# A change to a kernel

A Trainium2 kernel in raw Bass. Each change is traced through the code before it is run; then its result is given, and at the end why.

## The inputs

From the reference program:

~~~python
kernel_name = 'mk_gnn_preln_d2_gnn_r8_d3d61d'
~~~

The reference program's inputs, by name, type and shape:

~~~text
x: float32 [1250, 1024]
src: int32 [20000]
dst: int32 [20000]
edge_weight: float32 [20000]
L0_gnn_wenc: float32 [500, 1024]
L0_gnn_benc: float32 [500]
L0_gnn_wdec: float32 [1024, 500]
L0_gnn_bdec: float32 [1024]
L0_gnn_conv_weight: float32 [500, 500]
L0_gnn_lin_weight: float32 [500, 500]
L1_gnn_W: float32 [1024, 1024]
L1_gnn_b: float32 [1024]
~~~

## The kernel

This version passes the check below. Parts that the changes do not touch are left out, as marked.

~~~python
from contextlib import ExitStack
import concourse.bass as bass
from concourse import mybir
ALU = mybir.AluOpType
ACT = mybir.ActivationFunctionType
AX = mybir.AxisListType.X
F32 = mybir.dt.float32
F32R = mybir.dt.float32r
F16 = mybir.dt.float16
BF16 = mybir.dt.bfloat16
I32 = mybir.dt.int32
N = 1250
E = 20000
DIM = 1024
EMB = 500
PB = 125
NB = 10
FB = 4
KB = 8
NG = 5
GN = 250
# ... lines 22 to 29 left out
HW = NWIN // 2 + 1
# ... lines 31 to 33 left out
GSCALE = 1024.0
MAGIC = 12582912.0
CH = E // PB
NT = 1264
# ... lines 38 to 43 left out
R1 = 5984
RA = R1 + 13120
A_SLOT = 10016
RC = RA + NG * A_SLOT
RH = RC + 25024
H_SLOT = 8000
RW = RH + NG * H_SLOT
RZ = RW + 32000
Z_SLOT = 16000
RN = RZ + 2 * Z_SLOT
RX = RN + 4064
RG = RW + NB * 4096
RB = RG + NB * 4096
REND = 225152
QUART = 8192
UNIT = 2016
RFREE = R1 + 7 * QUART
# ... lines 61 to 65 left out
    def __init__(self, sem, events, by=1):
        self.sem = sem
        self.by = by
        self.events = list(events)
        self.values = {e: (i + 1) * by for i, e in enumerate(self.events)}
        self.n = 0
    def at(self, *event):
        return self.sem, self.values[event]
    def up(self, *event):
        assert self.events[self.n] == event, (self.events[self.n], event)
        self.n += 1
        return self.sem, self.by
class Steps:
    def __init__(self, sem):
        self.sem = sem
        self.n = 0
    def up(self):
        self.n += 1
        return self.sem, 1
    def now(self):
        return self.sem, self.n
def f32(ap):
    return ap.bitcast(F32)
def build(nc, x, src, dst, ew, dst_s, sd_rows, w_rows, wenc, benc, conv, lin, wdec, W, b, out):
    ctx = ExitStack()
    def sem(name):
        return ctx.enter_context(nc.semaphore(name))
    def signal(name, events, by=1):
        return Signal(sem(name), events, by)
    def at(name, offset, shape, dt):
        return nc.alloc_sbuf_tensor_at(name, shape, dt, offset=SBUF0 + offset)
# ... lines 97 to 115 left out
    stats = small("stats", [128, NB, 2, 6], F32, 4)
    mv = small("mv", [128, NB, 2], F32, 4)
    col = {name: small(name, [128, NB], F32, 4) for name in
# ... lines 119 to 135 left out
    CT = at("CT", RH - NB * 2 * NT, [128, NB, NT], F16)
# ... lines 137 to 139 left out
    hlo, hhi = ([h_all[:, g, i] for g in range(NG)] for i in range(2))
# ... lines 141 to 167 left out
    lnlo = at("lnlo", RZ + Z_SLOT, [128, FB, EMB], F32R)
    lnhi = at("lnhi", RZ + Z_SLOT + 8000, [128, FB, EMB], F32R)
    h2hi = at("h2hi", RW, [128, NB, EMB], F32R)
    h2lo = at("h2lo", RW + 20000, [128, NB, EMB], F32R)
# ... lines 172 to 190 stand in the diff
    RQ = RFREE + 3 * UNIT
    raw_at = {"B11": R1, "B22": R1 + QUART, "B12": R1 + 2 * QUART, "B21": R1 + 3 * QUART, "S1": R1 + 4 * QUART,
              "S6": R1 + 5 * QUART, "S7": R1 + 6 * QUART}
    B32 = {name: at(f"{name}_32", o, [128, 4, 512], F32) for name, o in raw_at.items()}
# ... lines 195 to 218 left out
    ps_all = ctx.enter_context(nc.psum_tensor("ps", [128, 8, 512], F32))
    ps = [ps_all[:, i, :] for i in range(8)]
# ... lines 221 to 238 left out
    assert [i for h in hots for i in h] == list(range(NBATCH))
    turn_at = {2: 2, 3: 2, 4: 6, 5: 7, 6: 9, 7: 10, 8: 13, 9: 14}
# ... lines 241 to 247 stand in the diff
    before8 = {item: SEQ[n - 8] if n >= 8 else None for n, item in enumerate(SEQ)}
    def turn_bank(k, h):
        return 5 - h if k in (1, 3, 5) else 6 + h
    AGGS = ((0, 1), (2,), (3, 4))
    agg_of = [p for p, gs in enumerate(AGGS) for _ in gs]
    def agg_bank(p, fo):
        return (p * FB + fo) % 6
    def agg_put(g, fo):
        n0 = GN * (g - AGGS[agg_of[g]][0])
        return ps[agg_bank(agg_of[g], fo)][0:PB, n0:n0 + GN]
    A_CUT = (5, 5, 8, 5, 5)
    def A_part(g, q):
        return slice(A_CUT[g], NB) if q else slice(0, A_CUT[g])
    def A_hi(g, q):
        return Ahi_mid[q][:, :, :] if g == 2 else Ahi[:, g - AGGS[agg_of[g]][0], A_part(g, q), :]
    A_FIRST = [(g, q) for q in (0, 1) for g in AGGS[0]]
# ... lines 264 to 271 stand in the diff
    KC = [(k, c) for k in range(NB) for c in range(2)]
    d_d5 = signal("d_d5", [()], 16)
# ... lines 274 to 281 left out
    d_wd = signal("d_wd", [()], 16)
    d_c = signal("d_c", one(NB + 1), 16)
    d_ct = signal("d_ct", one(NB), 16)
    d_x1 = [signal(f"d_x1_{k}", [("x",), ("away",), ("biased",)], 16) for k in range(NB)]
# ... lines 286 to 311 left out
    def whi_ok(f, h):
        return whi_p.at(f, h) if (f, h) in whi_p.values else whi_a.at(f, 0)
    wlo_ok = signal("wlo_ok", one(FB))
# ... lines 315 to 321 stand in the diff
    parts_ok = signal("parts_ok", [()])
    got_sum = signal("got_sum", [()])
    flag_ok = signal("flag_ok", [()])
    hot_ok = signal("hot_ok", one(NBATCH))
# ... lines 326 to 328 left out
    cvlo_ok = signal("cvlo_ok", one(2))
    lnhi_ok = signal("lnhi_ok", [()])
    lnlo_ok = signal("lnlo_ok", [()])
    conv_done = signal("conv_done", one(NB))
# ... lines 333 to 360 stand in the diff
    glo_v = signal("glo_v", [(NB - 1, c) for c in range(2)])
    u_done = signal("u_done", [e[1:] for e in SEQ if e[0] == "u"])
    u_put = signal("u_put", [e[1:] for e in SEQ if e[0] == "u"])
    bias_ok = signal("bias_ok", one(NB))
# ... lines 365 to 367 left out
    W_SEQ = [e[1:] for e in SEQ if e[0] == "w"]
# ... lines 369 to 391 left out
    vs, As, gs = Steps(sem("vector_step")), Steps(sem("scalar_step")), Steps(sem("general_step"))
    def sync(q):
# ... lines 394 to 434 left out
        for k in range(NB):
            q.wait_ge(*diagC.at(k))
# ... lines 437 to 443 stand in the diff
        q.dma_start(bb[0:PB, :], b.to_broadcast([PB, DIM])).then_inc(*d_bb.up())
        q.wait_ge(*va_ok.at(NB - 1))
# ... lines 446 to 452 left out
        with q.If(general > 0):
            for k in range(NB):
# ... lines 455 to 461 stand in the diff
            q.dma_start(B32[name][:, :, :], W[int(name[1]) - 1, int(name[2]) - 1]).then_inc(*load.up())
        for k in range(NB):
            q.wait_ge(*bias_ok.at(k))
            q.dma_start(x1_d[k], x1[0:PB, k, :]).then_inc(*d_x1[k].up("away"))
# ... lines 466 to 471 left out
        for k in range(NB):
            q.wait_ge(*d_x1[k].at("away"))
            q.dma_start(x1b[0:PB, k, :], x1_d[k]).then_inc(*d_x1[k].up("biased"))
        for u in range(NG):
            for m, half, c in FINAL:
                k, cs = 2 * u + half, slice(512 * c, 512 * c + 512)
# ... lines 478 to 491 left out
    def gpsimd(p):
# ... lines 493 to 508 left out
        for f, h in whi_p.events:
            ks = slice(4 * h, 4 * h + 4)
            p.wait_ge(*d_we[f].at())
            p.tensor_copy(wehi[f][:, ks, :], we32[f][:, ks, :]).then_inc(*whi_p.up(f, h))
# ... lines 513 to 516 left out
        with p.If(general > 0):
# ... lines 518 to 520 left out
            p.iota(gi_d[0:PB, :], [[1, N]], base=0, channel_multiplier=0, allow_small_or_imprecise_dtypes=True
                   ).then_inc(*g_made.up(0))
# ... lines 523 to 540 stand in the diff
            one_of, other, op = {5: ((0, 0), (0, 1), ALU.add), 2: ((1, 0), (1, 1), ALU.add), 1: ((0, 0), (1, 1), ALU.add),
                                 6: ((1, 0), (0, 0), ALU.subtract), 7: ((0, 1), (1, 1), ALU.subtract)}[m]
            if u:
                p.wait_ge(*w_done.at(u - 1, m))
            p.tensor_tensor(S32[m][:, :, :], quarter(u, *one_of), quarter(u, *other), op).then_inc(*S_ok.up(u, m))
        def row_lo(u, m):
            i = {3: 0, 4: 1}.get(m)
            of = S32[m][:, :, :] if i is None else quarter(u, i, i)
            o_ap = Slo[m][:, :, :] if i is None else Ulo[u][:, 4 * i:4 * i + 4, i * PB:i * PB + PB]
            p.wait_ge(*Shi_ok.at(u, m))
            p.tensor_tensor(o_ap, of, f32(Shi[W_SEQ.index((u, m)) % 6][:, :, :]), ALU.subtract).then_inc(*Slo_ok.up(u, m))
# ... lines 552 to 571 left out
    def scalar(a):
# ... lines 573 to 594 left out
        def z_relu(k, h):
            kw = dict(scale=col["rstd"][0:PB, k:k + 1], bias=col["nb"][0:PB, k:k + 1])
            part = xn[k % NXN][0:PB, 512 * h:512 * h + 512]
            a.wait_ge(*norm_ok.at(norm_of[k]))
            a.activation(part, part, ACT.Relu, **kw).then_inc(*relu_a.up(k, h))
# ... lines 600 to 607 left out
        def enc_sigmoid(s):
            g, f = SLOTS[s][1:]
            a.wait_ge(*enc_done.at(g, f))
# ... lines 611 to 618 stand in the diff
            bank = 3 + u % 3
            v = ps[bank][0:PB, 0:500].rearrange("p (w x l a) -> p x a w l", w=WD, x=2, l=WD, a=NB)
            g, d0 = divmod(u * 25, GN)
# ... lines 622 to 625 left out
        def conv_evac_hi(k):
            a.wait_ge(*conv_done.at(k))
            a.activation(h2hi[0:PB, k, :], ps[(NE + k) % 3][0:PB, 0:EMB], ACT.Copy).then_inc(*h2hi_ok.up(k))
# ... lines 629 to 636 left out
        for s, slot in enumerate(SLOTS):
# ... lines 638 to 652 left out
            half = (len(done) + 1) // 2
# ... lines 654 to 681 left out
            if s in (17, 18):
                js = slice(2 * s - 34, 2 * s - 32)
                a.wait_ge(*d_cv.at())
                a.activation(cvhi[:, js, :], cv32[:, js, :], ACT.Copy).then_inc(*cvhi_ok.up(s - 17))
            if s == 19:
                a.wait_ge(*d_lin.at())
                a.activation(lnhi[:, :, :], ln32[:, :, :], ACT.Copy).then_inc(*lnhi_ok.up())
            if slot[0] == "conv":
                conv_evac_hi(slot[1])
        def split_A(g, q):
# ... lines 692 to 694 left out
                a.wait_ge(*conv_done.at(NB - 1))
            if g > 2:
# ... lines 697 to 706 stand in the diff
                a.wait_ge(*deg_a.at(k - 2))
            a.activation(vjunk[0:PB, :], C[0:PB, k, :], ACT.Copy, accum_out=col["deg"][0:PB, k:k + 1]
# ... lines 709 to 711 left out
        for k in range(0, NB, 2):
            degree(k)
# ... lines 714 to 745 stand in the diff
            a.activation(U_all[:, us[0]:us[-1] + 1, k, :],
                         ps[bank8["u", p, k]][:, 0:len(us) * GN].rearrange("p (g n) -> p g n", n=GN), ACT.Copy
                         ).then_inc(*u_put.up(p, k))
        def W_hi(m):
# ... lines 750 to 753 left out
            if ORDER.index(m) < 5:
                for k in range(2 * ORDER.index(m), 2 * ORDER.index(m) + 2):
                    a.wait_ge(*d_x1[k].at("away"))
            a.activation(Bhi[m][:, :, :], B32[B_OF[m]][:, :, :], ACT.Copy).then_inc(*Bhi_ok.up(m))
        def row_hi(u, m):
# ... lines 759 to 761 left out
            if m in (3, 4):
                i = m - 3
                a.wait_ge(*u_put.at(u // 2, KB - 1))
                of = U32[u][:, 4 * i:4 * i + 4, i * PB:i * PB + PB]
            else:
                a.wait_ge(*S_ok.at(u, m))
                of = S32[m][:, :, :]
# ... lines 769 to 789 left out
        for i in range(2):
            cs = slice(256 * i, 256 * i + 256)
            a.wait_ge(*half_ok.at(i))
            a.dma_start(out[k * PB + 120:(k + 1) * PB, cs], x1b[120:PB, k, cs]).then_inc(*d_side.up(i))
    def vector(v):
# ... lines 795 to 816 left out
        def with_eps(c0, c1, scale=1.0):
            return v.tensor_scalar(col["ve"][0:PB, c0:c1], mv[0:PB, c0:c1, 1], scale, EPS, ALU.mult, ALU.add)
        def norm_step(n):
            c0, c1 = NORMS[n]
            cs = slice(c0, c1)
# ... lines 822 to 854 left out
        def z_lo(k, hs=(0, 1)):
            g, i = divmod(k, 2)
            for h in hs:
                o_ap = zlo[g % 2][:, 4 * h:4 * h + 4, i * PB:i * PB + PB]
# ... lines 859 to 896 left out
        def edge_keys():
            src_i = sdw[0:HW, :, 0, :]
            K = [k[0:HW] for k in kf]
# ... lines 900 to 920 left out
            v.tensor_reduce(got[0:HW, :], K[5].rearrange("p a e -> p (a e)"), AX, ALU.add).then_inc(*key_ok.up("got"))
        def edge_weights():
            K = [k[0:HW] for k in kf]
# ... lines 924 to 927 left out
            v.tensor_tensor(K[0], ww[0:HW], kb[0:HW, 2], ALU.subtract).then_inc(*vs.up())
            v.wait_ge(*vs.now())
            v.tensor_copy(kb[0:HW, 3], K[0]).then_inc(*vs.up())
            v.wait_ge(*vs.now())
# ... lines 932 to 939 stand in the diff
        norm_stats(1)
        norm_step(0)
# ... lines 942 to 1001 left out
        with v.If(general > 0):
# ... lines 1003 to 1022 left out
            for k in range(NB):
# ... lines 1024 to 1048 left out
                for half in range(2):
# ... lines 1050 to 1053 left out
                    v.tensor_copy(g_clt[0:PB, 5 * half:5 * half + 5, :], view[:, 0:5, :]).then_inc(*g_take.up(k, f"turn{half}"))
# ... lines 1055 to 1062 left out
            last_lo()
        def split_A(g, q):
# ... lines 1065 to 1074 stand in the diff
            v.wait_ge(*diagC.at(k))
            v.tensor_reduce(col["deg"][0:PB, k:k + 1], C[0:PB, k, :], AX, ALU.add).then_inc(*deg_v.up(k))
        y, t, t2, deg = (col[name][0:PB, :] for name in ("ry", "rt", "rt2", "dr"))
        v.wait_ge(*deg_a.at(NB - 2))
        v.wait_ge(*deg_v.at(NB - 1))
        v.tensor_tensor(deg, col["deg"][0:PB, :], col["degx"][0:PB, :], ALU.add).then_inc(*dr_ok.up())
        v.wait_ge(*sq_ok.at())
        v.reciprocal(y, col["sq"][0:PB, :]).then_inc(*vs.up())
        v.wait_ge(*vs.now())
        v.tensor_tensor(t, y, y, ALU.mult).then_inc(*vs.up())
        v.wait_ge(*vs.now())
        v.tensor_tensor(t2, t, deg, ALU.mult).then_inc(*vs.up())
        v.wait_ge(*vs.now())
        v.tensor_scalar(t, t2, -0.5, 1.5, ALU.mult, ALU.add).then_inc(*vs.up())
        v.wait_ge(*vs.now())
        v.tensor_tensor(col["dinv"][0:PB, :], t, y, ALU.mult).then_inc(*dinv_ok.up())
# ... lines 1091 to 1100 stand in the diff
                for k in range(3 * fo, min(NB, 3 * fo + 3)):
                    if k:
# ... lines 1103 to 1112 stand in the diff
            v.tensor_scalar(col["dr"][0:PB, :], col["dinv"][0:PB, :], GSCALE, None, ALU.mult).then_inc(*gs.up())
            for j in range(3):
                v.wait_ge(*gs.now())
                ins = v.tensor_copy(dq[0:PB, :, j], col["dr"][0:PB, :])
                if j < 2:
                    ins.then_inc(*gs.up())
                    v.wait_ge(*gs.now())
                    v.tensor_tensor(col["dr"][0:PB, :], col["dr"][0:PB, :], dq[0:PB, :, j], ALU.subtract).then_inc(*gs.up())
# ... lines 1121 to 1126 left out
            v.tensor_scalar(col["vx"][0:PB, :], col["dr"][0:PB, :], 1.0 / GSCALE, None, ALU.mult).then_inc(*gs.up())
            v.wait_ge(*gs.now())
        v.wait_ge(*va_ok.at(NB - 1))
        v.tensor_tensor(col["vx"][0:PB, :], col["va"][0:PB, :], col["vx"][0:PB, :], ALU.add).then_inc(*vs.up())
# ... lines 1131 to 1149 stand in the diff
            if n == 1:
                v.tensor_tensor(t, y, y, ALU.mult).then_inc(*vs.up())
            if n == 2:
                v.tensor_tensor(t2, t, var, ALU.mult).then_inc(*vs.up())
            if n == 3:
                v.tensor_scalar(t, t2, -0.5, 1.5, ALU.mult, ALU.add).then_inc(*vs.up())
# ... lines 1156 to 1193 stand in the diff
        v.wait_ge(*dsc_ready)
        for k in range(NB):
            v.wait_ge(*(glo_p.at(k, 1) if k < NB - 1 else glo_v.at(k, 1)))
            v.scalar_tensor_tensor(x1[0:PB, k, :], bb[0:PB, :], col["vb"][0:PB, k:k + 1], x1[0:PB, k, :], ALU.mult, ALU.add
                                   ).then_inc(*bias_ok.up(k))
        v.tensor_scalar(col["dr"][0:PB, :], col["dsc"][0:PB, :], -1.0, None, ALU.mult).then_inc(*vs.up())
        minus_ready = vs.now()
        def W_sum(m, o, one_of, other, op):
            v.tensor_tensor(B32[o][:, :, :], B32[one_of][:, :, :], B32[other][:, :, :], op).then_inc(*Bsum_ok.up(m))
# ... lines 1203 to 1241 left out
    def tensor(t):
        def mm(o_ap, lhsT, rhs, start, stop):
            return t.matmul(o_ap, lhsT, rhs, start=start, stop=stop)
# ... lines 1245 to 1268 left out
        def enc(s, ws):
            g, f = SLOTS[s][1:]
            i = g % 2
            o_ap = slot_bank(s)[0:PB, 0:GN]
# ... lines 1273 to 1325 left out
        def conv_block(s, ws):
# ... lines 1327 to 1332 left out
            for j in range(FB):
                L, H = hlo[g][0:PB, j, n0:n0 + PB], hhi[g][0:PB, j, n0:n0 + PB]
# ... lines 1335 to 1348 left out
        def adj_window(w):
# ... lines 1350 to 1357 left out
            S, bank = s_hot[r][:, q, :, g], ps[3 + u % 3]
# ... lines 1359 to 1407 left out
        def count_again():
# ... lines 1409 to 1412 left out
            for k in range(NB):
# ... lines 1414 to 1433 left out
                for half in range(2):
# ... lines 1435 to 1437 left out
                    ins.then_inc(*g_sums.up(k, f"turn{half}"))
        def agg_sums(step, fo):
            n = len(AGGS[step])
            return ps[agg_bank(step, fo)][0:PB, 0:n * GN].rearrange("p (g n) -> p g n", n=GN)
# ... lines 1442 to 1448 stand in the diff
                t.wait_ge(*A_put.at(NU - 1))
            o_ap, fs = agg_sums(step, fo), slice(fo * PB, fo * PB + PB)
# ... lines 1451 to 1453 left out
            for j in range(FB):
                H, L = h_all[0:PB, gs, 1, j, :], h_all[0:PB, gs, 0, j, :]
# ... lines 1456 to 1460 left out
        def agg_edges(step, fo):
            o_ap, fs = agg_sums(step, fo), slice(fo * PB, fo * PB + PB)
            g0, last = AGGS[step][0], AGGS[step][-1]
            for k in range(NB):
                hi, lo = h2hi[0:PB, k, fs], h2lo[0:PB, k, fs]
                H = Ahi_mid[k // 8][0:PB, k % 8:k % 8 + 1, :] if step == 1 else Ahi[0:PB, :, k, :]
                L = A_lo[0:PB, g0:last + 1, k * GN:(k + 1) * GN]
# ... lines 1468 to 1481 left out
        def degrees_extra():
            t.wait_ge(*g_dq.at())
            for k in range(NB):
                i = k % 2
                t.wait_ge(*clt_in[i].at("v", k))
                for d in range(NB):
# ... lines 1488 to 1518 stand in the diff
        def u_mm(k, bank, p, d):
            us = PAIRS[p]
            o_ap, ct = bank[:, 0:len(us) * GN], CT[0:PB, d, us[0] * GN:(us[-1] + 1) * GN]
            ks = slice(k * 128, (k + 1) * 128)
# ... lines 1523 to 1525 left out
            if p == 0:
                t.wait_ge(*(glo_p.at(d, 1) if d < NB - 1 else glo_v.at(d, 1)))
# ... lines 1528 to 1540 left out
        def u_group(p, extra):
# ... lines 1542 to 1552 left out
            for k in range(KB):
                bank = bank_of(("u", p, k))
# ... lines 1555 to 1559 left out
        def w_product(u, m):
            o_ap = bank_of(("w", u, m))[0:PB, 0:512]
            H = Shi[W_SEQ.index((u, m)) % 6]
            i = {3: 0, 4: 1}.get(m)
            L = Slo[m] if i is None else Ulo[u][:, 4 * i:4 * i + 4, i * PB:i * PB + PB]
# ... lines 1565 to 1577 left out
        def last_product(u, m):
            H, L = Shi[W_SEQ.index((u, m)) % 6], Slo[m]
# ... lines 1580 to 1584 left out
            for i, done in enumerate((half_done, w_done)):
                cs, bank = slice(256 * i, 256 * i + 256), banks[i]
# ... lines 1587 to 1629 left out
def _layout(x, src, dst, edge_weight, L0_gnn_wenc, L0_gnn_benc, L0_gnn_wdec, L0_gnn_bdec, L0_gnn_conv_weight,
            L0_gnn_lin_weight, L1_gnn_W, L1_gnn_b):
    import numpy as np
    x, src, dst, ew, wenc, benc, wdec, bdec, conv, lin, W, b = (np.asarray(a) for a in (
# ... lines 1634 to 1642 left out
    wd = np.zeros((128, FB, DIM), wdec.dtype)
    wd[:PB] = wdec.T.reshape(FB, PB, DIM).transpose(1, 0, 2)
    wd[PB, 0] = bdec
    laid = {
# ... lines 1647 to 1650 left out
        "w_rows": windows(ew, 0),
        "wenc": wenc.reshape(FB, PB, KB, 128).transpose(0, 3, 2, 1),
# ... lines 1653 to 1659 stand in the diff
    return {name: np.ascontiguousarray(laid[name]) for name in _INS}
def kernel(**inputs):
# ... lines 1662 to 1673 left out
~~~

## The check

Each version is built for the chip and then run in the instruction-level simulator with its race detector on. The run must end, and the outputs must be finite and agree with the reference within bounds. A version can fail by a data race, a semaphore race, a deadlock, NaN or inf, wrong values, a read of memory that it has not written, or a refusal by the build. The simulator fills memory that was never written with NaN and refuses most reads of bytes that still belong to an earlier tile.

## Change 1, to the kernel above

~~~diff
--- before.py
+++ after.py
@@ -172,19 +172,27 @@
     Ahi = at("Ahi", RX, [128, 2, NB, GN], F32R)
     Ahi_mid = [at("Ahi_mid_0", RZ + 8000, [128, 8, GN], F32R), at("Ahi_mid_1", RN, [128, 2, GN], F32R)]
     assert RN + 2000 <= RX
-    oulo = [at("oulo_0", R1, [128, FB, GN], F32R)] + hlo[:NG - 1]
-    ouhi = [at("ouhi_0", R1 + 4000, [128, FB, GN], F32R)] + hhi[:NG - 1]
-    wd32 = at("wd32", RA, [128, FB, DIM], F32)
-    wdlo = at("wdlo", RA, [128, FB, DIM], F32R)
-    wdhi = [at(f"wdhi_{j}", o, [128, DIM], F32R) for j, o in enumerate(
-        [RA + 16384 + j * 4096 for j in range(3)] + [RH + 4 * H_SLOT])]
-    assert 16384 + 3 * 4096 <= 3 * A_SLOT
+    ou = [at(f"ou_{g}", RH + g * H_SLOT, [128, FB, GN], F32) for g in range(NG)]
+    oulo = [at(f"oulo_{g}", RH + g * H_SLOT, [128, FB, GN], F32R) for g in range(NG)]
+    oS = [at(f"oS_{g}", RH + g * H_SLOT + 4000, [128, 4, 2, PB], F32) for g in range(NG)]
+    oSlo = [at(f"oSlo_{g}", RH + g * H_SLOT + 4000, [128, 4, 2, PB], F32R) for g in range(NG)]
+    ohi = [at(f"ohi_{g}", RG + g * 8192, [128, 7, 2, PB], F32R) for g in range(NG)]
+    V = [at(f"V_{i}", RA + 40960 + i * 2048, [128, 512], F32) for i in range(2)]
+    V5 = [at(f"V5_{i}", RA + 45056 + i * 2048, [128, 512], F32) for i in range(2)]
+    assert RG + 7000 <= RZ + Z_SLOT and RA + 49152 <= RH - NB * 2 * NT
+    wd32 = at("wd32", RA, [128, 4, 2, 512], F32)
+    D_AT = {1: RA, 5: RA + 4096, 2: RA + 8192, 3: RA + 12288, 7: RA + 16384, 6: RA + 20480, 4: RA + 24576}
+    DHI_AT = {1: R1, 2: R1 + 4096, 6: R1 + 8192, 5: RA + 28672, 7: RA + 32768, 3: RA + 36864, 4: RB + 4096}
+    D32 = {1: wd32[:, 0], 5: wd32[:, 1], 2: wd32[:, 2], 3: wd32[:, 3]}
+    D32.update({m: at(f"D32_{m}", D_AT[m], [128, 2, 512], F32)[:, :, :] for m in (7, 6, 4)})
+    Dlo = {m: at(f"Dlo_{m}", o, [128, 2, 512], F32R) for m, o in D_AT.items()}
+    Dhi = {m: at(f"Dhi_{m}", o, [128, 2, 512], F32R) for m, o in DHI_AT.items()}
+    assert RA + 28672 <= RA + 3 * A_SLOT and RA + 40960 <= RFREE and R1 + 12288 <= RA
     x1 = at("x1", RW, [128, NB, DIM], F32)
     ghi = [at(f"ghi_{i}", RG + i * 4096, [128, DIM], F16) for i in range(NB)]
     glo = [at(f"glo_{i}", RG + i * 4096 + 2048, [128, DIM], F16) for i in range(NB)]
     bb = at("bb", RB, [128, DIM], F32)
-    t32o = [RB + 4096, RB + 6144, R1 + 8192, R1 + 10240]
-    t32 = [at(f"t32_{i}", t32o[i], [128, 512], F32) for i in range(4)]
+    t32 = [at(f"t32_{i}", RH + i * 2048, [128, 512], F32) for i in range(3)]
     U_all = at("U_all", RH, [128, NG, KB, GN], F32)
     U_lo = at("U_lo", RH, [128, NG, KB, GN], F32R)
     U32, Ulo = ([a[:, u] for u in range(NG)] for a in (U_all, U_lo))
@@ -241,7 +249,12 @@
     V_SUMS = (0, 1, 2, 4, 7)
     def windows_of(i):
         return range(i * BATCH, min(NWIN, (i + 1) * BATCH))
-    WD_AT = ((0, 1), (2,), (3,), ())
+    D_ORDER = (1, 6, 2, 5, 3, 7, 4)
+    D_OP = {1: 0, 2: 1, 4: 2, 5: 3, 6: 4, 7: 5, 3: 6}
+    D_BANKS = (7, 0, 1, 6, 2, 3, 4, 5)
+    D_READ = {1: "x11a", 6: "V", 2: "x11b", 5: "V5", 3: "x12", 7: "x22", 4: "x21b"}
+    def op_part(m):
+        return 0 if D_OP[m] < 2 else min(D_OP[m], 3) - 1
     PAIRS = ((0, 1), (2, 3), (4,))
     SEQ = [("u", p, k) for p in range(len(PAIRS)) for k in range(KB)] + [("w", u, m) for u in range(NG) for m in ORDER]
     bank8 = {item: (2 + n) % 8 for n, item in enumerate(SEQ)}
@@ -264,8 +277,16 @@
     AGG = [(p, fo, gs, [(2, fo)] if p == 0 and fo < 2 else
             [(g, fo) for g in AGGS[2]] if p == 1 and fo < 2 else [])
            for p, gs in enumerate(AGGS) for fo in range(FB)]
-    def dec_bank(k, c):
-        return (2 * k + c) % 6
+    def dec_bank(g, m):
+        return D_BANKS[(7 * g + D_ORDER.index(m)) % 8]
+    def op_view(g, i, quarters, sums):
+        return (quarters[g][0:PB, 0:FB, 0:PB], quarters[g][0:PB, 2:FB, PB:2 * PB], sums[g][0:PB])[i]
+    def op_of(g, i):
+        return op_view(g, i, ou, oS)
+    def op_low(g, i):
+        return op_view(g, i, oulo, oSlo)
+    def op_high(g, i):
+        return (ohi[g][0:PB, 0:2].rearrange("p a j n -> p (a j) n"), ohi[g][0:PB, 2], ohi[g][0:PB, 3:7])[i]
     def one(n):
         return [(i,) for i in range(n)]
     GF = [(g, f) for g in range(NG) for f in range(FB)]
@@ -315,7 +336,6 @@
     enc_done = signal("enc_done", GF)
     hhi_ok = signal("hhi_ok", GF)
     hlo_ok = signal("hlo_ok", GF)
-    one_row = signal("one_row", one(4))
     key_ok = signal("key_ok", [("s",), ("key",), ("got",), ("w",)])
     key_turn = signal("key_turn", one(2))
     edge_ok = signal("edge_ok", [()])
@@ -333,28 +353,38 @@
     h2hi_ok = signal("h2hi_ok", one(NB))
     h2lo_ok = signal("h2lo_ok", one(NB))
     settled = signal("settled", [()])
-    one_row0 = signal("one_row0", [()])
     diagC = signal("diagC", one(NB))
     A_PARTS = [(g, q) for gs in AGGS for q in (0, 1) for g in gs]
     ahi_ok = signal("ahi_ok", A_PARTS)
     alo_ok = signal("alo_ok", A_PARTS)
     agg_done = signal("agg_done", [(p, fo) for p in range(len(AGGS)) for fo in range(FB)])
     OU_PARTS = [(g, fo) for gs in AGGS for fo in range(FB) for g in gs]
-    ouhi_ok = signal("ouhi_ok", OU_PARTS)
-    oulo_ok = signal("oulo_ok", OU_PARTS)
+    ou_ok = signal("ou_ok", OU_PARTS)
+    oS_ok = signal("oS_ok", one(NG))
+    ones_ok = signal("ones_ok", one(NG))
+    OP_PARTS = [(g, i) for g in range(NG) for i in range(3)]
+    ohi_ok = signal("ohi_ok", OP_PARTS)
+    olo_v = signal("olo_v", OP_PARTS[:9])
+    olo_p = signal("olo_p", OP_PARTS[9:])
+    ps_step = Steps(sem("pool_step"))
     deg_a = signal("deg_a", [(k,) for k in range(0, NB, 2)])
     deg_v = signal("deg_v", [(k,) for k in range(1, NB, 2)])
     dr_ok = signal("dr_ok", [()])
     sq_ok = signal("sq_ok", [()])
     dinv_ok = signal("dinv_ok", [()])
     va_ok = signal("va_ok", one(NB))
-    wdhi_ok = signal("wdhi_ok", one(FB))
-    wdlo_ok = signal("wdlo_ok", one(FB))
-    dec_done = signal("dec_done", KC)
-    x1_ok = signal("x1_ok", KC)
-    ve_ok = signal("ve_ok", one(NB))
-    sqk_ok = signal("sqk_ok", one(NB))
-    nb2_ok = signal("nb2_ok", one(NB))
+    dsum_ok = signal("dsum_ok", [(7,), (5,), (6,), (4,)])
+    dhi_ok = signal("dhi_ok", [(1,), (2,), (6,), (5,), (3,), (7,), (4,)])
+    dlo_v = signal("dlo_v", [(1,), (2,), (6,), (3,), (7,), (4,)])
+    dlo_p = signal("dlo_p", [(5,)])
+    GM = [(g, m) for g in range(NG) for m in D_ORDER]
+    dec_done = signal("dec_done", GM)
+    add_ok = signal("add_ok", [(g, what) for g in range(NG) for what in ("V", "x11a", "x11b", "V5", "x12", "x21a", "x22", "x21b")])
+    kept_ok = signal("kept_ok", one(NG))
+    side_ok = signal("side_ok", [(g, what) for g in range(NG) for what in ("x21", "x12", "x22")])
+    ve_ok = signal("ve_ok", one(NG))
+    sqk_ok = signal("sqk_ok", one(NG))
+    nb2_ok = signal("nb2_ok", one(NG))
     ghi_ok = signal("ghi_ok", one(NB))
     t32_ok = signal("t32_ok", KC)
     glo_p = signal("glo_p", [(k, c) for k in range(NB - 1) for c in range(2)])
@@ -437,7 +467,7 @@
             q.dma_start(c_d.ap()[k * PB:(k + 1) * PB, :], C[0:PB, k, :]).then_inc(*d_c.up(k))
         q.dma_start(c_d.ap()[N:NT + 1, :], C[0:NT + 1 - N, 0, :]).then_inc(*d_c.up(NB))
         q.wait_ge(*agg_done.at(0, FB - 1))
-        q.dma_start(wd32[:, :, :], wdec).then_inc(*d_wd.up())
+        q.dma_start(wd32[:, :, :, :], wdec).then_inc(*d_wd.up())
         q.wait_ge(*agg_done.at(len(AGGS) - 1, FB - 1))
         for k in range(NB):
             q.dma_start(x1[:, k, :], x[k]).then_inc(*d_x1[k].up("x"))
@@ -455,7 +485,7 @@
                 if k >= 2:
                     q.wait_ge(*clt_used.at("v", k - 2))
                 load_clt(k % 2, "v", k)
-        q.wait_ge(*dec_done.at(NB - 1, 1))
+        q.wait_ge(*dec_done.at(NG - 1, D_ORDER[-1]))
         q.wait_ge(*glo_p.at(NB - 2, 1))
         q.wait_ge(*glo_v.at(NB - 1, 1))
         for name, load in d_B.items():
@@ -523,18 +553,82 @@
             p.memset(gz[0:PB, :], 0.0).then_inc(*g_made.up(1))
         p.wait_ge(*win_done.at(NWIN - 1))
         p.wait_ge(*settled.at())
-        p.memset(f32(ouhi[0][:, 0, :]), 1.0).then_inc(*one_row0.up())
         p.wait_ge(*A_put.at(NU - 1))
         p.wait_ge(*made_v.at("loops"))
         for k in range(NB):
             d_ap = C[0:PB, k, k * PB:(k + 1) * PB]
             p.tensor_tensor(d_ap, d_ap, loops[0:PB, 0:PB], ALU.add).then_inc(*diagC.up(k))
-        for k in range(NB - 1):
+        def op_sums(g):
+            A11, A12, A21, A22 = (ou[g][0:PB, 2 * j:2 * j + 2, i * PB:i * PB + PB] for i in range(2) for j in range(2))
+            S1, S2, S3, S4 = (oS[g][0:PB, i] for i in range(4))
+            p.wait_ge(*ou_ok.at(g, FB - 1))
+            p.tensor_tensor(S1, A21, A22, ALU.add).then_inc(*ps_step.up())
+            first = ps_step.now()
+            p.tensor_tensor(S3, A11, A21, ALU.subtract)
+            p.wait_ge(*first)
+            p.tensor_tensor(S2, S1, A11, ALU.subtract).then_inc(*ps_step.up())
+            p.wait_ge(*ps_step.now())
+            p.tensor_tensor(S4, A12, S2, ALU.subtract).then_inc(*oS_ok.up(g))
+        def op_ones(g):
+            p.memset(f32(ohi[g][:, 0, 0, :]), 1.0)
+            p.memset(f32(ohi[g][:, 3, 0, :]), 1.0).then_inc(*ones_ok.up(g))
+        def op_lo(g, i):
+            p.wait_ge(*ohi_ok.at(g, i))
+            p.tensor_tensor(op_low(g, i), op_of(g, i), f32(op_high(g, i)), ALU.subtract).then_inc(*olo_p.up(g, i))
+        def wd_sum(m, one_of, other):
+            p.tensor_tensor(D32[m][0:PB + 1], one_of[0:PB + 1], other[0:PB + 1], ALU.subtract).then_inc(*dsum_ok.up(m))
+        def wd_lo(m):
+            p.wait_ge(*dhi_ok.at(m))
+            p.tensor_tensor(Dlo[m][0:PB + 1], D32[m][0:PB + 1], f32(Dhi[m][0:PB + 1]), ALU.subtract).then_inc(*dlo_p.up(m))
+        def gather_lo(k):
             for c in range(2):
                 p.wait_ge(*t32_ok.at(k, c))
                 cs = slice(512 * c, 512 * c + 512)
-                p.tensor_tensor(glo[k][0:PB, cs], t32[(2 * k + c) % 4][0:PB, :], ghi[k][0:PB, cs], ALU.subtract
+                p.tensor_tensor(glo[k][0:PB, cs], t32[(2 * k + c) % 3][0:PB, :], ghi[k][0:PB, cs], ALU.subtract
                                 ).then_inc(*glo_p.up(k, c))
+        op_sums(0)
+        op_sums(1)
+        p.wait_ge(*agg_done.at(1, FB - 1))
+        op_ones(0)
+        p.wait_ge(*d_wd.at())
+        B11, B12, B21, B22 = (wd32[:, i] for i in range(4))
+        wd_sum(7, B22, B12)
+        p.wait_ge(*dsum_ok.at(7))
+        wd_sum(5, B12, B11)
+        p.wait_ge(*dsum_ok.at(5))
+        wd_sum(6, B22, D32[5])
+        p.wait_ge(*dsum_ok.at(6))
+        wd_sum(4, B21, D32[6])
+        op_sums(2)
+        p.wait_ge(*agg_done.at(2, 0))
+        op_ones(1)
+        op_ones(2)
+        p.wait_ge(*agg_done.at(2, FB - 1))
+        op_ones(3)
+        op_ones(4)
+        wd_lo(5)
+        def side_add(g, what, of, after):
+            k, c = 2 * g + int(what[1]) - 1, int(what[2]) - 1
+            r = x1[0:PB, k, 512 * c:512 * c + 512]
+            p.wait_ge(*add_ok.at(g, after))
+            if what == "x21":
+                p.wait_ge(*d_x1[k].at("x"))
+            p.tensor_tensor(r, r, of[g % 2][0:PB, :], ALU.add).then_inc(*side_ok.up(g, what))
+        for g in range(NG):
+            side_add(g, "x21", V, "V")
+            if g < 2:
+                op_sums(g + 3)
+            else:
+                gather_lo((0, 2, 4)[g - 2])
+            side_add(g, "x12", V5, "x12")
+            side_add(g, "x22", V5, "x22")
+            if g < 2:
+                for i in range(3):
+                    op_lo(g + 3, i)
+            elif g < NG - 1:
+                gather_lo((1, 3)[g - 2])
+        for k in range(5, NB - 1):
+            gather_lo(k)
         def quarter(u, i, j):
             return U32[u][:, 4 * j:4 * j + 4, i * PB:i * PB + PB]
         def row_sum(u, m):
@@ -611,8 +705,6 @@
             if s == 0:
                 a.wait_ge(*d_be.at())
             a.activation(h32[g][0:PB, f, :], ps[s % 3][0:PB, 0:GN], ACT.Sigmoid, bias=benc_t[0:PB, f:f + 1])
-            if f == 0 and g < NG - 1:
-                a.wait_ge(*one_row.at(g))
             a.activation(hhi[g][0:PB, f, :], ps[s % 3][0:PB, 0:GN], ACT.Sigmoid, bias=benc_t[0:PB, f:f + 1]
                          ).then_inc(*hhi_ok.up(g, f))
         def adj_evac(u):
@@ -697,10 +789,27 @@
                 a.wait_ge(*agg_done.at(0, FB - 1))
             a.activation(A_hi(g, q)[0:PB], A32[g][0:PB, A_part(g, q), :], ACT.Copy).then_inc(*ahi_ok.up(g, q))
         def agg_evac(g, fo):
-            if (g, fo) == (0, 0):
-                a.wait_ge(*one_row0.at())
             a.wait_ge(*agg_done.at(agg_of[g], fo))
-            a.activation(ouhi[g][0:PB, fo, :], agg_put(g, fo), ACT.Copy).then_inc(*ouhi_ok.up(g, fo))
+            a.activation(ou[g][0:PB, fo, :], agg_put(g, fo), ACT.Copy).then_inc(*ou_ok.up(g, fo))
+        def op_hi(g):
+            a.wait_ge(*ones_ok.at(g))
+            a.wait_ge(*oS_ok.at(g))
+            for i in range(3):
+                a.activation(op_high(g, i), op_of(g, i), ACT.Copy).then_inc(*ohi_ok.up(g, i))
+        def keep_product(g):
+            if g >= 2:
+                a.wait_ge(*side_ok.at(g - 2, "x21"))
+                a.wait_ge(*add_ok.at(g - 2, "V5"))
+            a.wait_ge(*dec_done.at(g, 1))
+            a.activation(V[g % 2][0:PB, :], ps[dec_bank(g, 1)][0:PB, 0:512], ACT.Copy).then_inc(*kept_ok.up(g))
+        def wd_hi(m):
+            if m in (1, 2, 3):
+                a.wait_ge(*d_wd.at())
+            else:
+                a.wait_ge(*dsum_ok.at(m))
+            if m == 1:
+                a.wait_ge(*va_ok.at(NB - 1))
+            a.activation(Dhi[m][0:PB + 1], D32[m][0:PB + 1], ACT.Copy).then_inc(*dhi_ok.up(m))
         def degree(k):
             a.wait_ge(*diagC.at(k))
             if k >= 2:
@@ -714,32 +823,49 @@
         a.wait_ge(*dr_ok.at())
         a.activation(col["sq"][0:PB, :], col["dr"][0:PB, :], ACT.Sqrt).then_inc(*sq_ok.up())
         for step, fo, groups, parts in AGG:
+            if (step, fo) == (2, FB - 1):
+                a.wait_ge(*agg_done.at(step, fo))
+                wd_hi(5)
+                wd_hi(3)
+                keep_product(0)
+                wd_hi(7)
+                wd_hi(4)
             for n in groups:
                 agg_evac(n, fo)
             for part in parts:
                 split_A(*part)
-            if step == 2:
+            if (step, fo) == (1, FB - 1):
+                wd_hi(1)
+                wd_hi(2)
+                op_hi(0)
+            if step == 2 and fo < 2:
                 if fo == 0:
-                    a.wait_ge(*d_wd.at())
-                for j in WD_AT[fo]:
-                    a.activation(wdhi[j][:, :], wd32[:, j, :], ACT.Copy).then_inc(*wdhi_ok.up(j))
-        def norm2_root(k):
-            a.wait_ge(*ve_ok.at(k))
-            a.activation(col["sq"][0:PB, k:k + 1], col["ve"][0:PB, k:k + 1], ACT.Sqrt).then_inc(*sqk_ok.up(k))
+                    wd_hi(6)
+                op_hi(fo + 1)
+        def norm2_root(g):
+            ks = slice(2 * g, 2 * g + 2)
+            a.wait_ge(*ve_ok.at(g))
+            a.activation(col["sq"][0:PB, ks], col["ve"][0:PB, ks], ACT.Sqrt).then_inc(*sqk_ok.up(g))
         def norm2_apply(k):
             kw = dict(scale=col["sc2"][0:PB, k:k + 1], bias=col["nb2"][0:PB, k:k + 1])
-            a.wait_ge(*nb2_ok.at(k))
+            a.wait_ge(*nb2_ok.at(k // 2))
             a.activation(ghi[k][0:PB, :], x1[0:PB, k, :], ACT.Relu, **kw).then_inc(*ghi_ok.up(k))
             for c in range(2):
-                if k >= 2:
-                    a.wait_ge(*glo_p.at(k - 2, c))
-                a.activation(t32[(2 * k + c) % 4][0:PB, :], x1[0:PB, k, 512 * c:512 * c + 512], ACT.Relu, **kw
+                n = 2 * k + c
+                if n >= 3:
+                    a.wait_ge(*glo_p.at(*KC[n - 3]))
+                a.activation(t32[n % 3][0:PB, :], x1[0:PB, k, 512 * c:512 * c + 512], ACT.Relu, **kw
                              ).then_inc(*t32_ok.up(k, c))
-        for k in range(NB):
-            norm2_root(k)
-            if k > 0:
-                norm2_apply(k - 1)
-        norm2_apply(NB - 1)
+        op_hi(3)
+        keep_product(1)
+        for g in range(NG):
+            norm2_root(g)
+            if g == 0:
+                op_hi(4)
+            norm2_apply(2 * g)
+            if g + 2 < NG:
+                keep_product(g + 2)
+            norm2_apply(2 * g + 1)
         def u_evac(p, k):
             us = PAIRS[p]
             a.wait_ge(*u_done.at(p, k))
@@ -932,8 +1058,6 @@
             v.tensor_tensor(K[2], K[0], kb[0:HW, 3], ALU.subtract).then_inc(*vs.up())
             v.wait_ge(*vs.now())
             v.tensor_copy(kb[0:HW, 4], K[2]).then_inc(*key_ok.up("w"))
-        for g in range(NG - 1):
-            v.memset(f32(hhi[g][:, 0, :]), 1.0).then_inc(*one_row.up(g))
         v.wait_ge(*d_d5.at())
         v.tensor_copy(d16[0:5, :], d5[0:5, :]).then_inc(*d16_ok.up())
         norm_stats(0)
@@ -1065,10 +1189,13 @@
             v.wait_ge(*ahi_ok.at(g, q))
             v.tensor_tensor(Alo[g][0:PB, A_part(g, q), :], A32[g][0:PB, A_part(g, q), :], f32(A_hi(g, q)[0:PB]),
                             ALU.subtract).then_inc(*alo_ok.up(g, q))
-        def agg_evac(g, fo):
-            v.wait_ge(*ouhi_ok.at(AGGS[agg_of[g]][-1], fo))
-            v.tensor_tensor(oulo[g][0:PB, fo, :], agg_put(g, fo), f32(ouhi[g][0:PB, fo, :]), ALU.subtract
-                            ).then_inc(*oulo_ok.up(g, fo))
+        def op_lo(g):
+            for i in range(3):
+                v.wait_ge(*ohi_ok.at(g, i))
+                v.tensor_tensor(op_low(g, i), op_of(g, i), f32(op_high(g, i)), ALU.subtract).then_inc(*olo_v.up(g, i))
+        def wd_lo(m):
+            v.wait_ge(*dhi_ok.at(m))
+            v.tensor_tensor(Dlo[m][0:PB + 1], D32[m][0:PB + 1], f32(Dhi[m][0:PB + 1]), ALU.subtract).then_inc(*dlo_v.up(m))
         for part in A_FIRST:
             split_A(*part)
         for k in range(1, NB, 2):
@@ -1091,10 +1218,18 @@
         v.wait_ge(*dinv_ok.at())
         v.tensor_scalar(col["dsc"][0:PB, :], col["dinv"][0:PB, :], 1.0 / GSCALE, None, ALU.mult).then_inc(*vs.up())
         for step, fo, groups, parts in AGG:
-            for n in groups:
-                agg_evac(n, fo)
             for part in parts:
                 split_A(*part)
+            if (step, fo) == (1, FB - 1):
+                v.wait_ge(*dsum_ok.at(5))
+                wd_lo(1)
+                v.wait_ge(*dsum_ok.at(4))
+                wd_lo(2)
+                op_lo(0)
+            if step == 2 and fo < 2:
+                if fo == 0:
+                    wd_lo(6)
+                op_lo(fo + 1)
             if step == 0:
                 if fo == 0:
                     v.wait_ge(*d_drow.at())
@@ -1103,10 +1238,6 @@
                         v.wait_ge(*va_ok.at(k - 1))
                     v.tensor_tensor_reduce(vjunk[0:PB, :], C[0:PB, k, :], dinv_row[0:PB, :], 1.0, 0.0, ALU.mult, ALU.add,
                                            col["va"][0:PB, k:k + 1]).then_inc(*va_ok.up(k))
-            if step == 2:
-                for j in WD_AT[fo]:
-                    v.wait_ge(*wdhi_ok.at(j))
-                    v.tensor_tensor(wdlo[:, j, :], wd32[:, j, :], f32(wdhi[j][:, :]), ALU.subtract).then_inc(*wdlo_ok.up(j))
         dsc_ready = vs.now()
         with v.If(general > 0):
             v.memset(ps[7][0:PB, 0:32], 0.0).then_inc(*gs.up())
@@ -1131,19 +1262,45 @@
         v.wait_ge(*vs.now())
         v.tensor_tensor(col["vb"][0:PB, :], col["vx"][0:PB, :], col["dinv"][0:PB, :], ALU.mult).then_inc(*vs.up())
         vb_ready = vs.now()
-        def residual(k, c):
+        def add_product(g, m, what):
+            k, c = 2 * g + int(what[1]) - 1, int(what[2]) - 1
             r = x1[0:PB, k, 512 * c:512 * c + 512]
-            v.wait_ge(*d_x1[k].at("x"))
-            v.wait_ge(*dec_done.at(k, c))
-            v.tensor_tensor(r, r, ps[dec_bank(k, c)][0:PB, 0:512], ALU.add).then_inc(*x1_ok.up(k, c))
-        def norm2_stats(k, c):
-            v.wait_ge(*x1_ok.at(k, c))
+            if what in ("x11b", "x21b"):
+                v.wait_ge(*add_ok.at(g, what[:3] + "a"))
+            elif what == "x21a":
+                v.wait_ge(*side_ok.at(g, "x21"))
+            else:
+                v.wait_ge(*d_x1[k].at("x"))
+            v.wait_ge(*dec_done.at(g, m))
+            v.tensor_tensor(r, r, ps[dec_bank(g, m)][0:PB, 0:512], ALU.add).then_inc(*add_ok.up(g, what))
+        def shared_sum(g):
+            v.wait_ge(*kept_ok.at(g))
+            v.wait_ge(*dec_done.at(g, 6))
+            v.tensor_tensor(V[g % 2][0:PB, :], V[g % 2][0:PB, :], ps[dec_bank(g, 6)][0:PB, 0:512], ALU.add
+                            ).then_inc(*add_ok.up(g, "V"))
+        def right_sum(g):
+            if g >= 2:
+                v.wait_ge(*side_ok.at(g - 2, "x22"))
+            v.wait_ge(*add_ok.at(g, "V"))
+            v.wait_ge(*dec_done.at(g, 5))
+            v.tensor_tensor(V5[g % 2][0:PB, :], V[g % 2][0:PB, :], ps[dec_bank(g, 5)][0:PB, 0:512], ALU.add
+                            ).then_inc(*add_ok.up(g, "V5"))
+        def norm2_stats(g, half, c):
+            k = 2 * g + half
+            v.wait_ge(*{(0, 0): add_ok.at(g, "x11b"), (1, 0): add_ok.at(g, "x21b"), (0, 1): side_ok.at(g, "x12"),
+                        (1, 1): side_ok.at(g, "x22")}[half, c])
             return v.bn_stats(stats[0:PB, k, c, :], x1[0:PB, k, 512 * c:512 * c + 512])
-        def norm2_step(k, n):
-            ks = slice(k, k + 1)
+        def norm2_var(g):
+            v.wait_ge(*step_done[0])
+            v.bn_aggr(mv[0:PB, 2 * g, :], stats[0:PB, 2 * g].rearrange("p a s -> p (a s)"))
+            v.bn_aggr(mv[0:PB, 2 * g + 1, :], stats[0:PB, 2 * g + 1].rearrange("p a s -> p (a s)")).then_inc(*vs.up())
+            v.wait_ge(*vs.now())
+            with_eps(2 * g, 2 * g + 2).then_inc(*ve_ok.up(g))
+        def norm2_step(g, n):
+            ks = slice(2 * g, 2 * g + 2)
             y, t, t2, var, r, s2 = (col[name][0:PB, ks] for name in ("ry", "rt", "rt2", "ve", "rstd", "sc2"))
             if n == 0:
-                v.wait_ge(*sqk_ok.at(k))
+                v.wait_ge(*sqk_ok.at(g))
                 v.reciprocal(y, col["sq"][0:PB, ks]).then_inc(*vs.up())
             else:
                 v.wait_ge(*step_done[0])
@@ -1156,38 +1313,54 @@
             if n == 4:
                 v.tensor_tensor(r, t, y, ALU.mult).then_inc(*vs.up())
             if n == 5:
-                v.tensor_scalar(s2, r, col["dinv"][0:PB, ks], GSCALE, ALU.mult, ALU.mult).then_inc(*vs.up())
+                v.scalar_tensor_tensor(s2, r, GSCALE, col["dinv"][0:PB, ks], ALU.mult, ALU.mult).then_inc(*vs.up())
             if n == 6:
-                v.scalar_tensor_tensor(col["nb2"][0:PB, ks], mv[0:PB, k, 0:1], -1.0, s2, ALU.mult, ALU.mult
-                                       ).then_inc(*nb2_ok.up(k))
+                v.scalar_tensor_tensor(col["nb2"][0:PB, ks], mv[0:PB, ks, 0], -1.0, s2, ALU.mult, ALU.mult
+                                       ).then_inc(*nb2_ok.up(g))
             step_done[0] = vs.now()
         step_done = [None]
-        for k in range(NB):
-            residual(k, 0)
-            if k:
-                norm2_step(k - 1, 0)
-            residual(k, 1)
-            if k:
-                norm2_step(k - 1, 1)
-            norm2_stats(k, 0)
-            if k:
-                norm2_step(k - 1, 2)
-            norm2_stats(k, 1).then_inc(*vs.up())
-            stat_ready = vs.now()
-            if k:
-                for n in range(3, 7):
-                    norm2_step(k - 1, n)
-            v.wait_ge(*stat_ready)
-            v.bn_aggr(mv[0:PB, k, :], stats[0:PB, k].rearrange("p a s -> p (a s)")).then_inc(*vs.up())
-            v.wait_ge(*vs.now())
-            with_eps(k, k + 1).then_inc(*ve_ok.up(k))
+        def late_stats(g):
+            norm2_stats(g, 1, 0)
+            norm2_stats(g, 0, 1)
+            norm2_stats(g, 1, 1).then_inc(*vs.up())
+            step_done[0] = vs.now()
+        for g in range(NG):
+            if g == 0:
+                wd_lo(3)
+            else:
+                norm2_stats(g - 1, 1, 0)
+                norm2_stats(g - 1, 0, 1)
+            shared_sum(g)
+            add_product(g, 1, "x11a")
+            add_product(g, 2, "x11b")
+            if g == 0:
+                wd_lo(7)
+            else:
+                norm2_stats(g - 1, 1, 1).then_inc(*vs.up())
+                step_done[0] = vs.now()
+            right_sum(g)
+            if g == 0:
+                wd_lo(4)
+            else:
+                norm2_var(g - 1)
+            norm2_stats(g, 0, 0)
+            add_product(g, 3, "x12")
+            for n in range(4 if g else 0):
+                norm2_step(g - 1, n)
+            add_product(g, 7, "x21a")
+            add_product(g, 7, "x22")
+            for n in range(4, 7 if g else 4):
+                norm2_step(g - 1, n)
+            add_product(g, 4, "x21b")
+        late_stats(NG - 1)
+        norm2_var(NG - 1)
         for n in range(7):
-            norm2_step(NB - 1, n)
+            norm2_step(NG - 1, n)
         k = NB - 1
         for c in range(2):
             cs = slice(512 * c, 512 * c + 512)
             v.wait_ge(*t32_ok.at(k, c))
-            v.tensor_tensor(glo[k][0:PB, cs], t32[(2 * k + c) % 4][0:PB, :], ghi[k][0:PB, cs], ALU.subtract
+            v.tensor_tensor(glo[k][0:PB, cs], t32[(2 * k + c) % 3][0:PB, :], ghi[k][0:PB, cs], ALU.subtract
                             ).then_inc(*glo_v.up(k, c))
         v.wait_ge(*d_bb.at())
         v.wait_ge(*vb_ready)
@@ -1442,7 +1615,7 @@
         def agg_lin(step, fo):
             n = step * FB + fo
             if n >= 6:
-                t.wait_ge(*oulo_ok.at(AGGS[(n - 6) // FB][-1], (n - 6) % FB))
+                t.wait_ge(*ou_ok.at(AGGS[(n - 6) // FB][-1], (n - 6) % FB))
             elif n < 3:
                 t.wait_ge(*h2lo_ok.at(7 + n))
             else:
@@ -1488,31 +1661,40 @@
                     ins = mm(ps[7][0:PB, 3 * k:3 * k + 3], clt[i][0:PB, d, :], dq[0:PB, d, :], d == 0, d == NB - 1)
                 ins.then_inc(*clt_used.up("v", k))
         def decode():
-            for k in range(NB):
-                for c in range(2):
-                    m = 2 * k + c
-                    t.wait_ge(*(x1_ok.at(*KC[m - 6]) if m >= 6 else oulo_ok.at(*((2, m + 2) if m < 2 else (NG - 1, m - 2)))))
-                    g, i = divmod(k, 2)
-                    ns, cs = slice(i * PB, i * PB + PB), slice(512 * c, 512 * c + 512)
-                    o_ap = ps[dec_bank(k, c)][0:PB, 0:512]
-                    for j in range(FB):
-                        K = PB + 1 if j == 0 else PB
-                        H, L = ouhi[g][0:K, j, ns], oulo[g][0:PB, j, ns]
-                        if m == 0:
-                            t.wait_ge(*wdhi_ok.at(j))
-                        if c == 0 and i == 0:
-                            t.wait_ge(*oulo_ok.at(g, j))
-                        mm(o_ap, H, wdhi[j][0:K, cs], j == 0, False)
-                        if m == 0:
-                            t.wait_ge(*wdlo_ok.at(j))
-                        mm(o_ap, H, wdlo[0:K, j, cs], False, False)
-                        ins = mm(o_ap, L, wdhi[j][0:PB, cs], False, j == FB - 1)
-                    ins.then_inc(*dec_done.up(k, c))
+            for g in range(NG):
+                for m in D_ORDER:
+                    n = 7 * g + D_ORDER.index(m)
+                    if n >= 8:
+                        g0, i0 = divmod(n - 8, 7)
+                        t.wait_ge(*add_ok.at(g0, D_READ[D_ORDER[i0]]))
+                    elif n == 0:
+                        t.wait_ge(*ou_ok.at(2, FB - 1))
+                    elif n in (4, 7):
+                        t.wait_ge(*ou_ok.at(NG - 1, FB - 2 if n == 4 else FB - 1))
+                    o_ap = ps[dec_bank(g, m)][0:PB, 0:512]
+                    op, i = D_OP[m], op_part(m)
+                    q0, i0 = (0 if op == 0 else 2), (PB if op == 2 else 0)
+                    t.wait_ge(*ohi_ok.at(g, i))
+                    if g == 0:
+                        t.wait_ge(*dhi_ok.at(m))
+                    for j in range(2):
+                        K = PB + 1 if m in (1, 5) and j == 0 else PB
+                        mm(o_ap, ohi[g][0:K, op, j, :], Dhi[m][0:K, j, :], j == 0, False)
+                    t.wait_ge(*(olo_v if g < 3 else olo_p).at(g, i))
+                    for j in range(2):
+                        L = oulo[g][0:PB, q0 + j, i0:i0 + PB] if op < 3 else oSlo[g][0:PB, op - 3, j, :]
+                        mm(o_ap, L, Dhi[m][0:PB, j, :], False, False)
+                    if g == 0:
+                        t.wait_ge(*(dlo_v if (m,) in dlo_v.values else dlo_p).at(m))
+                    for j in range(2):
+                        K = PB + 1 if m in (1, 5) and j == 0 else PB
+                        ins = mm(o_ap, ohi[g][0:K, op, j, :], Dlo[m][0:K, j, :], False, j == 1)
+                    ins.then_inc(*dec_done.up(g, m))
         def bank_of(item):
             b4, bank = before8[item], bank8[item]
             if b4 is None:
-                if bank < 6:
-                    t.wait_ge(*x1_ok.at(*KC[18 + bank if bank < 2 else 12 + bank]))
+                g0, i0 = divmod(max(n for n in range(7 * NG) if D_BANKS[n % 8] == bank), 7)
+                t.wait_ge(*add_ok.at(g0, D_READ[D_ORDER[i0]]))
             else:
                 t.wait_ge(*(u_put.at(*b4[1:]) if b4[0] == "u" else last_term(*b4[1:])))
             return ps[bank]
@@ -1653,7 +1835,7 @@
         "benc": benc.reshape(FB, PB).T,
         "conv": pad_rows(conv.reshape(FB, PB, EMB).transpose(1, 0, 2), 0),
         "lin": pad_rows(lin.T.reshape(FB, PB, EMB).transpose(1, 0, 2), 0),
-        "wdec": wd,
+        "wdec": wd.reshape(128, 2, 2, 2, 512).transpose(0, 1, 3, 2, 4).reshape(128, 4, 2, 512),
         "W": W.T.reshape(2, 4, 128, 2, 512).transpose(0, 3, 2, 1, 4),
         "b": b.reshape(1, DIM),
     }
~~~

### Trace

1. Hunks in order.
   - Buffers: `ou`/`oulo` take each group's `hlo` bytes, `oS`/`oSlo` its `hhi` bytes. `ohi` goes at RG, `V`/`V5` in A slot 4, the D weights in RA, R1 and RB, and `t32` becomes three slots at RH.
   - Decode tables: seven products per group over eight banks.
   - Signals: `one_row`, `x1_ok` and the `wdhi`/`wdlo` pair go; `ou_ok`, `oS_ok`, `ones_ok`, `ohi_ok`, `olo_*`, `dsum_ok`, `dhi_ok`, `dlo_*`, `add_ok`, `kept_ok`, `side_ok` come.
   - Sync: the wd load shape and one wait. Pool: sums, ones, lows, side adds, gathers. Scalar: evacuation, highs, `keep_product`. Vector: lows, adds, norms per pair. Tensor: `agg_lin` wait, `decode`, `bank_of`. Layout: `wdec` reshaped.

2. Algebra. The layout gives index 2i+c, so `B11, B12, B21, B22` are `wd32[:, 0..3]`. Pool forms D7 = B22−B12, D5 = B12−B11, D6 = B22−D5, D4 = B21−D6. Operands are S1 = A21+A22, S2 = S1−A11, S3 = A11−A21, S4 = A12−S2. Then V = P1+P6 and V5 = V+P5; x11 gets P1+P2, x12 V5+P3, x21 V+P7+P4, x22 V5+P7. These are Winograd's identities with the sign of the fourth product folded into D4. `D_OP` maps 3 to S4, 4 to A22 and 7 to S3, which matches `op_view`, `q0` and `i0`.

3. Bias. Row 125 is nonzero only in B11 and B12 at j=0. Products 1 and 5 use K=126 there; row 125 of `ohi` ops 0 and 3 is 1.0 from `op_ones`, and `op_hi` writes only 0:125. P1 carries b1 and P5 carries b2−b1, so x11 and x21 get b1, x12 and x22 get b2. Correct.

4. In-place weights. `wd_lo(1)` overwrites B11: Vector waits `dsum_ok.at(5)` and `dhi_ok.at(1)`. `wd_lo(2)` overwrites B21 after `dsum_ok.at(4)`, which also covers B22's readers before `wd_lo(3)`. Pool overwrites B12 after `p.wait_ge(*dsum_ok.at(7))`. Signal orders match emission: `dhi_ok` 1,2,6,5,3,7,4 and `dlo_v` 1,2,6,3,7,4.

5. Does `ohi` land on live data? `ohi[0]` covers RZ+8960..15960, inside `Ahi_mid_0`; `op_ones(0)` waits `agg_done.at(1, FB - 1)`. `ohi[1]` and `ohi[2]` cover RZ+17152..24152 and RZ+25344..32344, over `lnlo`/`lnhi`, after `agg_done.at(2, 0)`. `ohi[3]` and `ohi[4]` touch `Ahi` and wait for `agg_done.at(2, FB - 1)`. The lin weights need all `agg_lin(2, *)` before `agg_edges(2, 0)`; the calling loop is left out. The old code put `oulo[4]` into `hlo[3]` right after `agg_done(2,0)`, and every `agg_lin(2, *)` reads that slot, so that order had to hold. `ou` over its own `hlo` needs the same order in steps 0 and 1; old `oulo[1]` over `hlo[0]` shows it for step 0. Step 1's call order is unprinted.

6. D buffers. D32_7, 6 and 4 reach RA+28672, inside slots 1 and 2, and are written after `agg_done(1,3)`. Dhi 5, 7 and 3 (RA+28672..40960) and `V` lie in slots 2 to 4 and are written after Scalar's `agg_done.at(2, 3)`. Dhi 1 at R1 waits `va_ok`. Dhi 4 at RB+4096 = RW+86016 overlaps the end of `Ahi` (RW+88064) and also follows `agg_done(2,3)`. `V5` ends at RA+49152; CT begins at RA+49824.

7. `t32` over `ou_0`/`oS_0`. The first write follows `nb2_ok.at(0)`, behind `x21b` of group 0 and so `dec_done(0, 4)`, the group's last product. Ghi and glo over `ohi[g]` follow the same chain. U_all follows the glo waits in `u_mm`.

8. Banks. n=0..7 use 7,0,1,6,2,3,4,5. Step 1 left banks 4,5,0,1 and step 2 banks 2..5. n=0 waits `ou_ok(2,3)`, n=4 `ou_ok(4,2)` for banks 2 to 4, n=7 `ou_ok(4,3)` for bank 5. n≥8 waits the last reader from `D_READ`; 7 maps to x22, issued after x21a. Could Scalar and Vector read product 1's bank together? The Trainium skill's PSUM page calls even two reads a collision. `shared_sum` waits `kept_ok` before Vector's `x11a`, so no. Pool touches no PSUM, and each Vector add has one PSUM input.

9. Bank 7 in the `general` branch: `v.memset(ps[7]...)` and the later read precede Vector's decode work, yet product n=0 waits on none of that. Where the tensor side sits is left out, and nothing printed shows the branch being taken. Left as a small risk.

10. Deadlock, start. Scalar at (2,3) stops in `keep_product(0)` before evacuating ou(3,3). Product n=0 needs ou_ok(2,3), ohi_ok(0,0), dhi 1, olo_v(0,0) and dlo 1, all emitted by (1,3). Product n=5 needs dhi 7, after the keep, and dlo 7, after `x11b`, which needs n=0..2 only. Product n=6 needs dlo 4, after `right_sum(0)`, which needs n=3 and Pool's `wd_lo(5)`. No cycle.

11. Deadlock, middle. `op_hi(4)` needs Pool's `op_sums(4)`, behind `add_ok(1,"V")`, behind `kept_ok(1)`, which Scalar issued earlier. `norm2_apply(1)` writes n=3 and waits glo_p(0,0); Pool's `gather_lo(0)` follows side x21 of group 2, needing `keep_product(2)`, issued before `norm2_apply(1)`. For k=3, n=7 waits glo_p(2,0), behind `keep_product(3)`, already issued. For k=4, n=9 waits glo_p(3,0), behind add x22 of group 3, which needs `norm2_root(2)`, already done.

12. Deadlock, last. n=19 waits glo_p(8,0), which Pool emits after its loop. Gather order 0,1,2,3,4,5.. matches `glo_p`. `add_ok` and `side_ok` each have one incrementing engine, in listed order.

13. Reuse and norms. `keep_product(g)` waits side x21 and V5 of g−2; `right_sum` waits side x22 of g−2. Stats wait the final add of each quarter. `norm2_var(0)` runs at g=1, after `step_done` is set. The scalar operand in step 5 becomes an immediate, with the two-column `dinv` as a tensor: legal.

14. Everything printed closes. The riskiest new access is `ou[g]` written over `hlo[g]`, with `ohi[1]`/`ohi[2]` over the lin weights; the line that closes it is `a.wait_ge(*agg_done.at(agg_of[g], fo))`, along with Pool's `agg_done` waits, given lin before edges in each step. A pass is forecast, with residual risk of a race in unprinted order.

Verdict before the run: it passes the check (chance of passing: 80 in 100).

### Result

The version passed the check.

## Why change 1 passed

A near version failed with a data race:

~~~text
PsumBankConflict: PSUM bank conflict (core 0): DVE READ(ps) and the earlier Activation READ(ps) both use PSUM bank 7, partitions 0-31, and nothing orders them: the earlier instruction is Activation instruction #256 and engine DVE is only synchronized with Activation instructions through #251.
Prior Instruction I-1323 : ACT Activation wait:S[dec_done]>=1 out=[dt.float32@V_0_173_set:[[512, 125], [1, 512]]] in=[dt.float32@ps_set+3584:[[4096, 125], [1, 512]], 0, 1, 0] func=ActivationFunctionType.Copy  update:S[kept_ok]++1
[cut]
~~~

From that version to this one:

~~~diff
--- before.py
+++ after.py
@@ -253,5 +253,5 @@
     D_OP = {1: 0, 2: 1, 4: 2, 5: 3, 6: 4, 7: 5, 3: 6}
     D_BANKS = (7, 0, 1, 6, 2, 3, 4, 5)
-    D_READ = {1: "V", 6: "V", 2: "x11b", 5: "V5", 3: "x12", 7: "x22", 4: "x21b"}
+    D_READ = {1: "x11a", 6: "V", 2: "x11b", 5: "V5", 3: "x12", 7: "x22", 4: "x21b"}
     def op_part(m):
         return 0 if D_OP[m] < 2 else min(D_OP[m], 3) - 1
@@ -380,5 +380,5 @@
     GM = [(g, m) for g in range(NG) for m in D_ORDER]
     dec_done = signal("dec_done", GM)
-    add_ok = signal("add_ok", [(g, what) for g in range(NG) for what in ("x11a", "V", "x11b", "V5", "x12", "x21a", "x22", "x21b")])
+    add_ok = signal("add_ok", [(g, what) for g in range(NG) for what in ("V", "x11a", "x11b", "V5", "x12", "x21a", "x22", "x21b")])
     kept_ok = signal("kept_ok", one(NG))
     side_ok = signal("side_ok", [(g, what) for g in range(NG) for what in ("x21", "x12", "x22")])
@@ -860,7 +860,7 @@
         keep_product(1)
         for g in range(NG):
-            if g == 1:
+            norm2_root(g)
+            if g == 0:
                 op_hi(4)
-            norm2_root(g)
             norm2_apply(2 * g)
             if g + 2 < NG:
@@ -1326,12 +1326,11 @@
             step_done[0] = vs.now()
         for g in range(NG):
-            add_product(g, 1, "x11a")
             if g == 0:
                 wd_lo(3)
             else:
                 norm2_stats(g - 1, 1, 0)
+                norm2_stats(g - 1, 0, 1)
             shared_sum(g)
-            if g:
-                norm2_stats(g - 1, 0, 1)
+            add_product(g, 1, "x11a")
             add_product(g, 2, "x11b")
             if g == 0:
~~~

The place that broke in the near version is product 1's bank, which two engines read. `keep_product` copies `ps[dec_bank(g, 1)]` to `V` on Scalar, and Vector adds the same bank into x11. Both readers wait on `dec_done` for product 1, which orders each after the matmuls but not after the other.

The near version's message names the pair: the Activation Copy into `V_0` from `ps_set+3584` (512 × 7, bank 7) and a DVE read. Vector was synchronized only through Activation instruction 251; the copy was 256. There the Vector loop began with `add_product(g, 1, "x11a")`. The only wait on `kept_ok` came later, in `shared_sum`.

In the passing version `shared_sum(g)` comes before x11a. Its `v.wait_ge(*kept_ok.at(g))` is met only when the copy has completed, and x11a follows on the same queue. `add_ok` lists "V" before "x11a" to match. `D_READ` names "x11a" for product 1, now the bank's last reader, so the matmul that reuses the bank waits for it.

The deciding rule, that two unordered reads of one bank by different engines conflict, comes from the message. The Trainium skill's PSUM page agrees: it reports the ScalarE-read with VectorE-read pairing raising the error on trn2.

The trace in hindsight. The forecast was right. Step 8 decided it: it asked whether Scalar and Vector could read product 1's bank together and closed that with the `kept_ok` wait in `shared_sum`, the order whose absence failed the near version. Step 14, though, ranked `ou[g]` over `hlo[g]` and `ohi[1]`/`ohi[2]` over the lin weights as riskiest, not this bank.

Steps 5 and 9 rested on left-out lines: where `agg_lin` stands in the tensor program, and where the tensor side of the `general` branch, which writes bank 7, stands. The pass settles the first for the simulated run. It settles the second only if that run took the branch, which nothing printed shows. Behaviour on a chip: not run.

To carry over. When a change lets two engines read one PSUM bank, check that the second reader waits on the first reader's completion, not merely on the matmul's, and that reuse of the bank waits for the last reader.
